# A change to a kernel

A Trainium2 kernel in raw Bass. Each change is traced through the code before it is run; then its result is given, and at the end why.

## The inputs

From the reference program:

~~~python
kernel_name = 'mk_adaln_ffn_d2_seqx_r4_fa6ca3'
~~~

The reference program's inputs, by name, type and shape:

~~~text
x: float32 [4, 512, 512]
cond_2048: float32 [4, 512]
L0_cond_W_ih: float32 [512, 1536]
L0_cond_W_hh: float32 [512, 1536]
L0_cond_b_ih: float32 [1536]
L0_cond_b_hh: float32 [1536]
L0_ffn_weight: float32 [512, 512]
L0_ffn_lora_A: float32 [8, 16, 512]
L0_ffn_lora_B: float32 [8, 512, 16]
L0_ffn_router_w: float32 [8, 512]
L1_ffn_gate_w: float32 [8, 512]
L1_ffn_gate_b: float32 [8]
L1_ffn_w1: float32 [8, 1024, 512]
L1_ffn_b1: float32 [8, 1024]
L1_ffn_w2: float32 [8, 512, 512]
L1_ffn_b2: float32 [8, 512]
~~~

## The kernel

This version passes the check below. Parts that the changes do not touch are left out, as marked.

~~~python
import numpy as np
import concourse.bass as bass
from concourse import mybir
from contextlib import ExitStack
F32 = mybir.dt.float32
F16 = mybir.dt.float16
I32 = mybir.dt.int32
U32 = mybir.dt.uint32
ACT = mybir.ActivationFunctionType
ALU = mybir.AluOpType
B, T, D = 4, 512, 512
P = 128
K = D // P
TB = 64
NB = T // TB
N = B * TB
G3 = 3 * K
E = 8
RANK = 16
HALF = (K * 2 * D + K * D) // 2
HEAD = 12
ITERS = 4
STEPS = (TB - HEAD) // ITERS
CHUNK = 512
CONV = 2 * 2 * HALF // CHUNK
TT = N // P
LORA_SCALE = 32.0 / RANK
AS, WS = 16.0, 64.0
PS = AS * WS
# ... lines 30 to 42 stand in the diff
    return [flat[s * len(flat) // STEPS:(s + 1) * len(flat) // STEPS] for s in range(STEPS)]
# ... lines 44 to 50 stand in the diff
        def sb(name, shape, dt):
            return ctx.enter_context(nc.sbuf_tensor(name, shape, dt))
        def pb(name):
# ... lines 54 to 56 left out
        whh = sb("whh", [P, 2, K, 3 * D], F16)
        wih = sb("wih", [P, 2, K, 3 * D], F16)
        wm = sb("wm", [P, 2, 2, 2, HALF], F16)
        wbase = sb("wbase", [P, 2, K, D], F16)
        wla = sb("wla", [P, 2, K, P], F16)
        wlb = sb("wlb", [P, 2, D], F16)
        gm = sb("gm", [P, 2, B, K, D], F16)
        wr = sb("wr", [P, K, E], F32)
# ... lines 65 to 72 stand in the diff
        bh = sb("bh", [P, G3], F32)
# ... lines 74 to 82 stand in the diff
        hxs = sb("hxs", [P, 2, K, N], F16)
# ... lines 84 to 91 stand in the diff
        ys = sb("ys", [P, 2, 2, N], F16)
        h = sb("h", [P, K, B], F32)
        hs = sb("hs", [P, K, 2, B], F16)
        part = sb("part", [P, 3, K, B], F32)
        pre = sb("pre", [P, 3, K, B], F32)
        rg = sb("rg", [P, K, B], F32)
        zg = sb("zg", [P, K, B], F32)
        ng = sb("ng", [P, K, B], F32)
        rn = sb("rn", [P, K, B], F32)
        na = sb("na", [P, K, B], F32)
        dh = sb("dh", [P, K, B], F32)
        zd = sb("zd", [P, K, B], F32)
        lg = sb("lg", [P, TT, E], F32)
        top = sb("top", [P, TT, E], F32)
        tix = sb("tix", [P, TT, E], U32)
        tif = sb("tif", [P, TT, 2], F32)
# ... lines 108 to 114 stand in the diff
        st_lb = x1[:, 2:4, :].rearrange("p k n -> p (k n)")
        flat = wb[:, :, :].rearrange("p e n -> p (e n)").rearrange("p (a n) -> p a n", n=D)
        g_in, g_w1, g_i1, g_t = (flat[:, i] for i in range(4))
        flat2 = x1[:, :, :].rearrange("p k n -> p (k n)").rearrange("p (a n) -> p a n", n=D)
        g_i0, g_w0 = flat2[:, 0], flat2[:, 1]
        g_int = hx[:, 0:2, :].rearrange("p k n -> p (k n)").bitcast(I32)
        g_a = hx[:, 2:4, :].rearrange("p k n -> p (k n)")
        bank_g = [pb(f"bank_g{i}") for i in range(3)]
        bank_gi = pb("bank_gi")
        bank_acc = [pb(f"bank_acc{i}") for i in range(2)]
# ... lines 125 to 131 stand in the diff
            if e < 6:
                return bank_gi[:, (e - 4) * N:(e - 3) * N]
            return bank_g[1][:, (e - 6) * N:(e - 5) * N]
        names = """
            const_in bias_in wih_in whh_in l0_in x_in xres_in grid_in
# ... lines 137 to 145 stand in the diff
        S = {n: sem(n) for n in names}
        stage_in = [sem("stage_in_a"), sem("stage_in_b")]
        stored = [sem("stored_a"), sem("stored_b")]
        w_in = [sem("w_in_a"), sem("w_in_b")]
        passed = {e.engine: sem(f"passed_{n}") for n, e in (("dve", nc.vector), ("pool", nc.gpsimd))}
        block = ctx.enter_context(nc.Block())
        TOP_CHAIN = 11
        GRU_CHAIN = 8
# ... lines 154 to 159 stand in the diff
        def apart(engine):
            engine.sem_inc(passed[engine.engine], 1)
        @block.sync
        def _(sp):
# ... lines 164 to 176 stand in the diff
            sp.wait_ge(S["x_split"], 1)
            sp.dma_start(xc[:, :, :], x[1]).then_inc(S["x_in"], 16)
            sp.wait_ge(S["weights_split"], 3)
            def load_half(n, par):
                sp.dma_start(wm32[0][:, par * HALF:(par + 1) * HALF],
                             w_moe[bass.ds(n, 1)] if not isinstance(n, int) else w_moe[n:n + 1]
# ... lines 183 to 185 left out
            def pair(it, more):
                for q in range(4):
                    if q == 0:
                        sp.wait_ge(S["grid_chain"], it * GRID_CHAIN + 1)
# ... lines 190 to 193 left out
                    sp.wait_ge(S["moe_lo"], (it * 4 + (q + 1)) * (HALF // CHUNK))
                    dst = scratch[bass.ds(n, 1)] if not isinstance(n, int) else scratch[n:n + 1]
                    sp.dma_start(dst, wm[:, 1, q % 2]).then_inc(stored[q % 2], 16)
                    if more or q < 2:
                        load_half(it * 4 + (q + 2), q % 2)
            with sp.Fori(0, ITERS - 1) as it:
                pair(it, True)
            pair(ITERS - 1, False)
            for par in range(2):
# ... lines 203 to 213 stand in the diff
                        sp.dma_start(wm[:, e].rearrange("p h l n -> p h (l n)"),
                                     experts[bass.ds(it * 2 + e, 1)]).then_inc(w_in[e], 16)
                with sp.Fori(0, ITERS) as it:
                    loads(it)
# ... lines 218 to 226 stand in the diff
            mm = nc.tensor.matmul
            def gru(t, wb_f=None):
                pe.wait_ge(S["h_ready"], t + 1)
                for g in (0, 2, 1):
                    if g == 1 and wb_f is not None:
                        pe.wait_ge(S["wb_dve"], wb_f + 1)
                    for j in range(K):
                        col = (g * K + j) * P
                        for k in range(K):
                            for w in range(2):
                                last = mm(pg[g][:, j], whh[:, w, k, col:col + P], hs[:, k],
                                          start=(k == 0 and w == 0), stop=(k == K - 1 and w == 1))
                    last.then_inc(S["gates_mm"], 1)
            def gi_piece(m, bank, done, j):
                k, w, a = GI[j]
                if j == 0 and not (isinstance(done, int) and done <= 0):
                    pe.wait_ge(S["gi_done"], done)
                lhs = wih[:, w, k, m * P:(m + 1) * P] if isinstance(m, int) else wih[:, w, k, bass.ds(m * P, P)]
                i = mm(bank[:, 0:N], lhs, xs[:, a, k], start=(j == 0), stop=(j == len(GI) - 1))
                if j == len(GI) - 1:
                    i.then_inc(S["gi_mm"], 1)
            def up_piece(f, it, i, j):
                half, k, w, a = UP[j]
                e, tile = i // K, i % K
                if j == 0:
                    if tile == 0:
                        pe.wait_ge(w_in[e], (f * ITERS + it + 1) * 16)
                    if i == 0:
                        pe.wait_ge(S["sample_lo"], f + 1)
                        pe.wait_ge(S["wb_act"], f * 2 + 2)
# ... lines 257 to 263 left out
            def down_piece(f, it, i, j):
                hh, w, a = DOWN[j]
# ... lines 266 to 268 left out
                at = K * 2 * D + tile * D + hh * P
                r = mm(bank_acc[hh // 2][:, (hh % 2) * N:(hh % 2 + 1) * N],
                       wm[:, e, at // HALF, w, at % HALF:at % HALF + P], ys[:, i % 2, a],
# ... lines 272 to 336 stand in the diff
                    if gru_on:
# ... lines 338 to 343 stand in the diff
                        if gru_on:
                            gru(g * TB + it * STEPS + (HEAD + s), f if ffn_on and s == 0 else None)
                        for kind, i, j in slots[s]:
# ... lines 347 to 353 stand in the diff
                                down_piece(f, it, i, j)
            pe.wait_ge(S["x_split"], 1)
            pe.wait_ge(S["weights_split"], 1)
            for m in range(G3):
# ... lines 358 to 371 stand in the diff
            def run(dst, src, func, **kw):
                return nc.scalar.activation(dst, src, func, **kw)
            def gru_r(t):
                act.wait_ge(S["r_pre"], t + 1)
                run(rg[:, :, :], pre[:, 0], ACT.Sigmoid, scale=1 / PS).then_inc(S["r_done"], 1)
            def gru_nz(t):
                act.wait_ge(S["n_pre"], t + 1)
                run(ng[:, :, :], na[:, :, :], ACT.Tanh, scale=1 / PS).then_inc(S["n_done"], 1)
                act.wait_ge(S["z_pre"], t + 1)
                run(zg[:, :, :], pre[:, 1], ACT.Sigmoid, scale=1 / PS).then_inc(S["z_done"], 1)
# ... lines 382 to 391 stand in the diff
                if not isinstance(chunk, int) or chunk:
                    act.wait_ge(S["gi_mm"], chunk * G3)
# ... lines 394 to 406 stand in the diff
                    act.wait_ge(S["h_kept"], f * TB + TB)
                    run(hx[:, :, :], hf[:, :, :, :].rearrange("p k b t -> p k (b t)"), ACT.Copy).then_inc(S["hx_copied"], 1)
                    act.wait_ge(S["hx_copied"], f + 1)
                    act.wait_ge(S["down_mm"], f * 32 + LEAD)
                    run(hxs[:, 0], hx[:, :, :], ACT.Copy).then_inc(S["h_hi"], 1)
                if s in (1, 8):
# ... lines 413 to 435 stand in the diff
                run(ys[:, i % 2, 0], lin[:, i % 2], ACT.Copy).then_inc(S["y_hi"], 1)
            def tile_end(f, it, i):
                act.wait_ge(S["up_mm"], f * 32 + it * 8 + (i + 1))
                act.wait_ge(S["y_done"], f * 32 + it * 8 + (i + FREE))
                run(glu[:, i % 2], bank_up[i % 2][:, 0:N], ACT.Sigmoid, scale=1.702 / PS,
                    bias=b1sig[:, bass.ds(it * 2 + i // K, 1), i % K]).then_inc(S["sig_done"], 1)
            def blk(g, gru_on, ffn_on, gi_on):
                f = g - 1
                for s in range(HEAD):
                    if gru_on:
                        gru_r(g * TB + s)
                    if ffn_on:
                        head_mid(s, f)
                    if gru_on:
                        gru_nz(g * TB + s)
                    if ffn_on:
# ... lines 452 to 457 stand in the diff
                    for s in range(STEPS):
                        t = g * TB + it * STEPS + (HEAD + s)
                        if gru_on:
                            gru_r(t)
                        if ffn_on and s:
                            for i in ups[s - 1]:
                                tile_mid(f, it, i)
                        if gru_on:
                            gru_nz(t)
                        if ffn_on:
# ... lines 468 to 474 stand in the diff
                                    moe_hi(it, c)
                    assert not ups[STEPS - 1]
            def moe_hi(it, c):
# ... lines 478 to 483 left out
                run(wm[:, 1, q % 2, 0, at:at + CHUNK], wm32[0][:, (q % 2) * HALF + at:(q % 2) * HALF + at + CHUNK],
                    ACT.Copy, scale=WS).then_inc(S["moe_hi"], 1)
# ... lines 486 to 488 left out
            run(wih_f[:, 0], wm32[0], ACT.Copy, scale=WS).then_inc(S["setup_act"], 1)
            x_hi(0)
# ... lines 491 to 497 stand in the diff
            run(wlb[:, 0], st_lb, ACT.Copy, scale=WS).then_inc(S["setup_act"], 1)
            act.wait_ge(S["setup_dve"], 8)
# ... lines 500 to 507 stand in the diff
            V = nc.vector
            tt_, ts_, stt_ = V.tensor_tensor, V.tensor_scalar, V.scalar_tensor_tensor
            def gru(t, base, static=False):
# ... lines 511 to 515 left out
                col = bass.ds(base, 1) if not isinstance(base, int) else slice(base, base + 1)
# ... lines 517 to 520 left out
                tt_(pre[:, 0], pg[0][:, :, 1], part[:, 0], ALU.add).then_inc(S["r_pre"], 1)
# ... lines 522 to 526 left out
                tt_(na[:, :, :], rn[:, :, :], gates(2), ALU.add).then_inc(S["n_pre"], 1)
                dve.wait_ge(S["gates_mm"], t * 3 + 3)
                link(tt_(part[:, 1], pg[1][:, :, 0], gates(1), ALU.add))
                tt_(pre[:, 1], pg[1][:, :, 1], part[:, 1], ALU.add).then_inc(S["z_pre"], 1)
# ... lines 531 to 538 left out
                tt_(hs[:, :, 1], h[:, :, :], hs[:, :, 0], ALU.subtract).then_inc(S["h_ready"], 1)
                assert n[0] == GRU_CHAIN, n
            def x_lo(chunk):
                dve.wait_ge(S["x_hi"], chunk + 1)
                stt_(xs[:, 1], xc[:, :, :], AS, xs[:, 0], ALU.mult, ALU.subtract).then_inc(S["x_split"], 1)
            def top_a(which, f):
                n = [0]
                base = (f * 2 + which) * TOP_CHAIN
                def link(i):
                    n[0] += 1
                    i.then_inc(S["top_chain"], 1)
                    dve.wait_ge(S["top_chain"], base + n[0])
                dve.wait_ge(S["router_mm"], f * 2 + which + 1)
# ... lines 552 to 563 left out
                tt_(tdf[:, :, 1:2], top[:, :, 1:2], top[:, :, 0:1], ALU.subtract).then_inc(S["top_diff"], 1)
                assert n[0] == 7
            def top_b(which, f):
                n = [7]
                base = (f * 2 + which) * TOP_CHAIN
                def link(i):
                    n[0] += 1
                    i.then_inc(S["top_chain"], 1)
                    dve.wait_ge(S["top_chain"], base + n[0])
                dve.wait_ge(S["top_prob"], f * 2 + which + 1)
                for tt in range(TT):
# ... lines 575 to 580 stand in the diff
                    dve.wait_ge(S["h_hi"], f + 1)
                    tt_(hxs[:, 1], hx[:, :, :], hxs[:, 0], ALU.subtract).then_inc(S["h_lo"], 1)
                if s in (1, 8):
# ... lines 584 to 610 stand in the diff
                dve.wait_ge(S["up_mm"], f * 32 + it * 8 + (i + 1))
                dve.wait_ge(S["y_lo"], f * 32 + it * 8 + (i + FREE))
                if i == 0:
                    dve.wait_ge(S["wb_act"], f * 2 + 2)
                    dve.wait_ge(S["wb_dve"], f + 1)
                dve.wait_ge(S["sig_done"], f * 32 + it * 8 + (i + 1))
                stt_(lin[:, i % 2], bank_up[i % 2][:, N:2 * N], b1s[:, bass.ds(e, 1), 1, i % K],
                     wb[:, bass.ds(e, 1)], ALU.add, ALU.mult)
                stt_(glu[:, i % 2], bank_up[i % 2][:, 0:N], b1s[:, bass.ds(e, 1), 0, i % K],
                     glu[:, i % 2], ALU.add, ALU.mult).then_inc(S["act_done"], 1)
            def moe_lo(it, c):
# ... lines 622 to 625 left out
                stt_(wm[:, 1, q % 2, 1, at:at + CHUNK], wm32[0][:, (q % 2) * HALF + at:(q % 2) * HALF + at + CHUNK],
                     WS, wm[:, 1, q % 2, 0, at:at + CHUNK], ALU.mult, ALU.subtract).then_inc(S["moe_lo"], 1)
            def blk(g, gru_on, ffn_on, gi_on):
                f = g - 1
                if gru_on:
                    dve.wait_ge(S["gi_done"], g * G3 + G3)
                for s in range(HEAD):
                    if gru_on:
                        gru(g * TB + s, (g % 2) * TB + s)
                    if ffn_on:
                        head(s, f)
                    if gi_on and s == 3:
                        x_lo(g + 1)
                slots = PAIR if ffn_on and gi_on else PAIR_FFN if ffn_on else ONLY_GI
                ups = ended(slots, "up")
                with dve.Fori(0, ITERS) as it:
                    for s in range(STEPS):
                        if gru_on:
                            gru(g * TB + it * STEPS + (HEAD + s), (g % 2) * TB + it * STEPS + (HEAD + s))
                        if ffn_on:
                            for i in ups[s]:
                                tile(f, it, i)
                        else:
                            for c in range(CONV):
                                if c * STEPS // CONV == s:
                                    moe_lo(it, c)
                if ffn_on:
                    dve.wait_ge(S["down_mm"], f * 32 + (32 + LEAD))
                    for q in range(2):
                        v = x1[:, 2 * q:2 * q + 2, :].rearrange("p k n -> p (k n)")
                        stt_(v, bank_acc[q][:, :], 1 / PS, v, ALU.mult, ALU.add).then_inc(S["final_done"], 1)
# ... lines 657 to 667 left out
            step(ts_(b1sig[:, :, :], b1s[:, :, 0], 1.702, None, ALU.mult))
            step(ts_(b1s[:, :, 1], b1s[:, :, 1], 1.0, None, ALU.add))
            step(ts_(b1s[:, :, :, :], b1s[:, :, :, :], PS, None, ALU.mult))
            step(ts_(bg16[:, :], bg16[:, :], AS, None, ALU.mult))
            step(ts_(h[:, :, :], h[:, :, :], AS, None, ALU.mult))
            dve.wait_ge(S["setup_act"], 1)
            stt_(wih_f[:, 1], wm32[0], WS, wih_f[:, 0], ALU.mult, ALU.subtract).then_inc(S["weights_split"], 1)
            x_lo(0)
# ... lines 676 to 681 stand in the diff
                 ALU.mult, ALU.subtract)
# ... lines 683 to 692 stand in the diff
            Q = nc.gpsimd
            def keep(t, col):
                pool.wait_ge(S["h_ready"], t + 2)
                apart(pool)
                dst = hf[:, :, :, col:col + 1] if isinstance(col, int) else hf[:, :, :, bass.ds(col, 1)]
                Q.tensor_copy(dst, h[:, :, :]).then_inc(S["h_kept"], 1)
            def grid_op(j, it):
# ... lines 700 to 705 left out
                ts, tt, cp = Q.tensor_scalar, Q.tensor_tensor, Q.tensor_copy
# ... lines 707 to 746 left out
            def tile_y(f, it, i):
                pool.wait_ge(S["act_done"], f * 32 + it * 8 + (i + 1 + LEAD))
                Q.tensor_tensor(lin[:, i % 2], glu[:, i % 2], lin[:, i % 2], ALU.mult).then_inc(S["y_done"], 1)
                pool.wait_ge(S["y_hi"], f * 32 + it * 8 + (i + 1))
                Q.tensor_tensor(ys[:, i % 2, 1], lin[:, i % 2], ys[:, i % 2, 0], ALU.subtract).then_inc(S["y_lo"], 1)
            def blk(g, gru_on, ffn_on, gi_on):
                f = g - 1
                for s in range(HEAD):
                    if ffn_on and s == 0:
# ... lines 756 to 764 stand in the diff
                    for s in range(STEPS):
                        if gru_on:
                            keep(g * TB + it * STEPS + (HEAD + s), it * STEPS + (HEAD + s))
                        if ffn_on:
                            for i in ups[s]:
                                tile_y(f, it, i)
                        else:
                            for j in range(s * OPS, (s + 1) * OPS):
                                grid_op(j, it)
            for n in ("act_done", "y_done", "y_lo", "down_mm"):
                Q.sem_inc(S[n], LEAD)
            Q.sem_inc(S["grid_chain"], 1)
# ... lines 777 to 789 stand in the diff
    import concourse.bacc as _bacc
    from concourse import mybir as _mybir
    from concourse.bass_utils import run_bass_kernel_spmd as _run
    a = {k: _np.asarray(v) for k, v in inputs.items()}
    eye = _np.eye(P, dtype=_np.float32)
    def rows(w):
        return w.reshape(-1, P, w.shape[-1]).transpose(1, 0, 2)
    w1 = a["L1_ffn_w1"].reshape(E, D, 2, D).transpose(0, 3, 2, 1)
# ... lines 798 to 800 left out
    b1 = a["L1_ffn_b1"].reshape(E, K, P, 2).transpose(2, 0, 3, 1)
    arrays = {
# ... lines 803 to 808 left out
        "b_hh": a["L0_cond_b_hh"].reshape(G3, P).T,
        "w_base": rows(a["L0_ffn_weight"].T).reshape(P, -1),
        "lora_a": rows(a["L0_ffn_lora_A"].reshape(E * RANK, D).T).reshape(P, -1),
        "lora_b": a["L0_ffn_lora_B"].transpose(0, 2, 1).reshape(E * RANK, D),
        "w_router": rows(a["L0_ffn_router_w"].T),
        "w_gate": rows(a["L1_ffn_gate_w"].T),
        "b_gate": a["L1_ffn_gate_b"].reshape(1, E),
        "w_moe": moe,
# ... lines 817 to 823 stand in the diff
    }
    arrays = {k: _np.ascontiguousarray(v) for k, v in arrays.items()}
# ... lines 826 to 828 left out
    out = nc.dram_tensor("out", (NB, P, K, N), F32, kind="ExternalOutput").ap()
# ... lines 830 to 833 left out
~~~

## The check

Each version is built for the chip and then run in the instruction-level simulator with its race detector on. The run must end, and the outputs must be finite and agree with the reference within bounds. A version can fail by a data race, a semaphore race, a deadlock, NaN or inf, wrong values, a read of memory that it has not written, or a refusal by the build. The simulator fills memory that was never written with NaN and refuses most reads of bytes that still belong to an earlier tile.

## Change 1, to the kernel above

~~~diff
--- before.py
+++ after.py
@@ -30,13 +30,16 @@
 YS = AS / (PS * PS)
 LEAD = 8
 FREE = LEAD - 1
-ORDER = [("up", 0), ("up", 1), ("down", 0), ("up", 2), ("down", 1), ("gi", 0), ("up", 3), ("down", 2),
-         ("up", 4), ("down", 3), ("gi", 1), ("up", 5), ("down", 4), ("up", 6), ("down", 5), ("up", 7),
-         ("down", 6), ("gi", 2), ("down", 7)]
+ORDER = [("up", 0), ("up", 1), ("down", 0), ("up", 2), ("down", 1), ("up", 3), ("down", 2), ("gi", 0),
+         ("up", 4), ("down", 3), ("up", 5), ("down", 4), ("up", 6), ("down", 5), ("up", 7),
+         ("down", 6), ("gi", 1), ("down", 7)]
+GI_PAIR = 2
+GI_HEAD = {5: (0, 1), 9: (2, 3)}
 PARTS = ((0, 0), (1, 0), (0, 1))
 UP = [(half, k, w, a) for half in range(2) for k in range(K) for w, a in PARTS]
 DOWN = [(h, w, a) for h in range(K) for w, a in PARTS]
 GI = [(k, w, a) for k in range(K) for w, a in PARTS]
+BASE = [(o, k, w, a) for o in range(K) for k in range(K) for w, a in PARTS]
 SIZE = {"up": len(UP), "down": len(DOWN), "gi": len(GI)}
 def pieces(kinds):
     flat = [(kind, i, j) for kind, i in ORDER if kind in kinds for j in range(SIZE[kind])]
@@ -44,7 +47,7 @@
 def ended(slots, kind):
     return [[i for k, i, j in slot if k == kind and j == SIZE[kind] - 1] for slot in slots]
 def adaln_ffn_kernel(nc, x, h0, grid, w_ih, w_hh, b_ih, b_hh, w_base, lora_a, lora_b, w_router,
-                     w_gate, b_gate, w_moe, b1, b2, ident, sel_rank, sel_all, iota_e, iota_f, out):
+                     w_gate, b_gate, w_moe, b1, b2, ident, sel_all, iota_e, iota_f, out):
     scratch = nc.dram_tensor("moe_split", (2 * E, P, 2, HALF), F16).ap()
     ctx = ExitStack()
     with ctx:
@@ -65,8 +68,7 @@
         wg = sb("wg", [P, K, E], F32)
         bg16 = sb("bg16", [P, E], F32)
         idt = sb("idt", [P, P], F32)
-        selr = sb("selr", [E, P], F32)
-        sela = sb("sela", [E, E, P], F32)
+        sela = sb("sela", [E, E, P], F16)
         iote = sb("iote", [P, E], F32)
         iotf = sb("iotf", [P, 2 * K], F32)
         bi = sb("bi", [P, G3], F32)
@@ -74,9 +76,10 @@
         bn = sb("bn", [P, K, B], F32)
         b1s = sb("b1s", [P, E, 2, K], F32)
         b1sig = sb("b1sig", [P, E, K], F32)
-        b2s = sb("b2s", [E, D], F32)
+        b2s = sb("b2s", [E, 2, D], F16)
         gi = sb("gi", [P, G3, B, 2 * TB], F32)
         xc = sb("xc", [P, K, N], F32)
+        xr = sb("xr", [P, K, N], F32)
         xs = sb("xs", [P, 2, K, N], F16)
         hf = sb("hf", [P, K, B, TB], F32)
         hx = sb("hx", [P, K, N], F32)
@@ -84,8 +87,7 @@
         x1 = sb("x1", [P, K, N], F32)
         x1s = sb("x1s", [P, 2, K, N], F16)
         wb = sb("wb", [P, E, N], F32)
-        wx = sb("wx", [P, N], F32)
-        axw = sb("axw", [P, N], F32)
+        axw = sb("axw", [P, TT, E, RANK], F32)
         axs = sb("axs", [P, 2, N], F16)
         glu = sb("glu", [P, 2, N], F32)
         lin = sb("lin", [P, 2, N], F32)
@@ -108,7 +110,9 @@
         tdf = sb("tdf", [P, TT, 2], F32)
         tpr = sb("tpr", [P, TT, 2], F32)
         tw = sb("tw", [P, 3, TT, E], F32)
-        wt = sb("wt", [E, N], F32)
+        wt = sb("wt", [E, 2, N], F16)
+        sela32 = hf[0:E].rearrange("p k b t -> p (k b t)").rearrange("p (e n) -> p e n", n=P)
+        b2f = hx[0:E, 0:2, :].rearrange("p k n -> p (k n)")
         wm32 = [wm[:, i].rearrange("p a b n -> p (a b n)").bitcast(F32) for i in range(2)]
         st_base = wb[:, :, :].rearrange("p e n -> p (e n)")
         st_la = x1[:, 0:2, :].rearrange("p k n -> p (k n)")
@@ -125,7 +129,9 @@
         bank_up = [pb(f"bank_up{i}") for i in range(2)]
         pg = [b[:, 0:K * 2 * B].rearrange("p (j s b) -> p j s b", s=2, b=B) for b in bank_g]
         p_log = bank_gi[:, 0:TT * E].rearrange("p (t e) -> p t e", e=E)
-        p_wt = bank_gi[0:E, N:2 * N]
+        p_wt = bank_acc[0][0:E, 0:N]
+        p_ax = bank_acc[0][:, 0:N].rearrange("p (t e r) -> p t e r", e=E, r=RANK)
+        gi_bank = (bank_gi, bank_acc[1])
         def p_wb(e):
             if e < 4:
                 return bank_up[e // 2][:, (e % 2) * N:(e % 2 + 1) * N]
@@ -137,9 +143,9 @@
             setup_dve setup_act weights_split moe_lo moe_hi
             h_ready gates_mm r_pre n_pre z_pre r_done n_done z_done gru_chain h_kept
             x_hi x_split gi_mm gi_done
-            hx_copied h_hi h_lo router_mm top_diff top_prob dense_w top_chain wt_mm wt_done
-            ax_mm wx_done axw_done ax_hi ax_lo l0_mm x1_done x1_hi x1_lo
-            sample_mm sample_done sample_hi sample_lo wb_mm wb_act wb_dve
+            hx_copied h_hi h_lo router_mm top_diff top_prob dense_w top_chain
+            axw_done axt_mm ax_hi ax_lo l0_mm x1_done x1_hi x1_lo
+            sample_mm sample_done sample_hi sample_lo wt_mm wt_hi wt_lo wb_mm wb_act wb_dve
             up_mm sig_done act_done y_done y_hi y_lo down_mm final_done out_stored
             grid_chain grid_done
         """.split()
@@ -154,6 +160,8 @@
         GRID_CHAIN = 11 + 7 * K
         OPS = GRID_CHAIN // STEPS
         assert OPS * STEPS == GRID_CHAIN
+        GI0 = sum(len(tiles) for tiles in GI_HEAD.values())
+        assert GI0 + ITERS * GI_PAIR == G3
         PAIR = pieces(("up", "down", "gi"))
         PAIR_FFN = pieces(("up", "down"))
         ONLY_GI = pieces(("gi",))
@@ -164,13 +172,13 @@
             sp.dma_start(wm32[0], w_ih).then_inc(S["wih_in"], 16)
             sp.dma_start(xc[:, :, :], x[0]).then_inc(S["x_in"], 16)
             for dst, src in ((bi[:, :], b_ih), (bh[:, :], b_hh), (h[:, :, :], h0),
-                             (b1s[:, :, :, :], b1), (b2s[:, :], b2),
+                             (b1s[:, :, :, :], b1), (b2f, b2),
                              (bg16[:, :], b_gate.to_broadcast([P, E]))):
                 sp.dma_start(dst, src).then_inc(S["bias_in"], 16)
             sp.dma_start(wm32[1], w_hh).then_inc(S["whh_in"], 16)
             for dst, src in ((st_base, w_base), (st_la, lora_a), (st_lb, lora_b)):
                 sp.dma_start(dst, src).then_inc(S["l0_in"], 16)
-            for dst, src in ((idt[:, :], ident), (selr[:, :], sel_rank), (sela[:, :, :], sel_all),
+            for dst, src in ((idt[:, :], ident), (sela32[:, :, :], sel_all),
                              (iote[:, :], iota_e), (iotf[:, :], iota_f), (wr[:, :, :], w_router),
                              (wg[:, :, :], w_gate)):
                 sp.dma_start(dst, src).then_inc(S["const_in"], 16)
@@ -203,11 +211,11 @@
                 sp.wait_ge(stored[par], 16 * E + 16)
             experts = scratch.rearrange("(e h) p l n -> e p h (l n)", h=2)
             def ffn_block(f, x_next):
+                src = x[f:f + 1] if isinstance(f, int) else x[bass.ds(f, 1)]
+                sp.dma_start(xr[:, :, :], src).then_inc(S["xres_in"], 16)
                 if x_next:
-                    sp.dma_start(xc[:, :, :], x[bass.ds((f + 2) % NB, 1)]).then_inc(S["x_in"], 16)
-                    sp.wait_ge(S["x_split"], f + 3)
-                src = x[f:f + 1] if isinstance(f, int) else x[bass.ds(f, 1)]
-                sp.dma_start(xc[:, :, :], src).then_inc(S["xres_in"], 16)
+                    sp.wait_ge(S["x_split"], f + 2)
+                    sp.dma_start(xc[:, :, :], x[bass.ds(f + 2, 1)]).then_inc(S["x_in"], 16)
                 def loads(it):
                     for e in range(2):
                         sp.wait_ge(S["down_mm"], f * 32 + it * 8 + K * (e + 1))
@@ -218,9 +226,10 @@
                 sp.wait_ge(S["final_done"], f * 2 + 2)
                 dst = out[f:f + 1] if isinstance(f, int) else out[bass.ds(f, 1)]
                 sp.dma_start(dst, x1[:, :, :]).then_inc(S["out_stored"], 16)
-            with sp.Fori(0, NB - 1) as f:
+            with sp.Fori(0, NB - 2) as f:
                 ffn_block(f, True)
-            ffn_block(NB - 1, False)
+            for f in (NB - 2, NB - 1):
+                ffn_block(f, False)
             sp.wait_ge(S["out_stored"], 16 * NB + 16)
         @block.tensor
         def _(pe):
@@ -272,65 +281,78 @@
                        start=False, stop=False, skip_group_check=True)
                 if j == len(DOWN) - 1:
                     r.then_inc(S["down_mm"], 1)
+            def base(f, first, last_):
+                if first == 0:
+                    pe.wait_ge(S["h_lo"], f + 1)
+                for o, k, w, a in BASE[first:last_]:
+                    mm(bank_up[o // 2][:, (o % 2) * N:(o % 2 + 1) * N], wbase[:, w, k, o * P:(o + 1) * P], hxs[:, a, k],
+                       start=(o % 2 == 0 and k == 0 and w == 0 and a == 0), stop=False, skip_group_check=True)
+            def sample(first, last_):
+                for l in range(first, last_):
+                    for b in range(B):
+                        dst = bank_acc[l // 2][:, (l % 2) * N + b * TB:(l % 2) * N + (b + 1) * TB]
+                        for k in range(K):
+                            for w, a in PARTS:
+                                i = mm(dst, gm[:, w, b, k, l * P:(l + 1) * P], x1s[:, a, k, b * TB:(b + 1) * TB],
+                                       start=(k == 0 and w == 0 and a == 0), stop=(k == K - 1 and a == 1))
+                i.then_inc(S["sample_mm"], 1)
+            def logits(w):
+                for tt in range(TT):
+                    for k in range(K):
+                        i = mm(p_log[:, tt], hx[:, k, tt * P:(tt + 1) * P], w[:, k], start=(k == 0), stop=(k == K - 1))
+                i.then_inc(S["router_mm"], 1)
             def head(s, f, t):
                 if s == 1:
                     pe.wait_ge(S["hx_copied"], f + 1)
+                    pe.wait_ge(S["h_lo"], f + 1)
                     for tt in range(TT):
                         for k in range(K):
-                            last = mm(p_log[:, tt], hx[:, k, tt * P:(tt + 1) * P], wr[:, k], start=(k == 0), stop=(k == K - 1))
-                    last.then_inc(S["router_mm"], 1)
-                if s in (3, 10):
-                    which = int(s == 10)
-                    pe.wait_ge(S["dense_w"], f * 2 + which + 1)
+                            for w, a in PARTS:
+                                mm(bank_acc[0][:, tt * P:(tt + 1) * P], hxs[:, a, k, tt * P:(tt + 1) * P], wla[:, w, k],
+                                   start=(k == 0 and w == 0 and a == 0), stop=(k == K - 1 and a == 1))
+                    logits(wr)
+                if s == 2:
+                    base(f, 0, 24)
+                if s == 3:
+                    pe.wait_ge(S["axw_done"], f + 1)
                     for tt in range(TT):
-                        last = mm(bank_gi[0:E, N + tt * P:N + (tt + 1) * P], tw[:, 2, tt], idt[:, :], start=True, stop=True)
-                    last.then_inc(S["wt_mm"], 1)
+                        i = mm(bank_acc[1][:, tt * P:(tt + 1) * P], axw[:, tt].rearrange("p e r -> p (e r)"), idt[:, :],
+                               start=True, stop=True)
+                    i.then_inc(S["axt_mm"], 1)
+                    base(f, 24, 40)
                 if s == 4:
-                    pe.wait_ge(S["wt_done"], f * 2 + 1)
-                    mm(bank_acc[0][:, 0:N], selr[:, :], wt[:, :], start=True, stop=True)
-                    pe.wait_ge(S["h_lo"], f + 1)
-                    for k in range(K):
-                        for w, a in PARTS:
-                            last = mm(bank_acc[0][:, N:2 * N], wla[:, w, k], hxs[:, a, k],
-                                      start=(k == 0 and w == 0 and a == 0), stop=(k == K - 1 and a == 1))
-                    last.then_inc(S["ax_mm"], 1)
-                if s == 5:
+                    base(f, 40, len(BASE))
                     pe.wait_ge(S["ax_lo"], f + 1)
                     for o in range(K):
-                        dst = bank_up[o // 2][:, (o % 2) * N:(o % 2 + 1) * N]
-                        for k in range(K):
-                            for w, a in PARTS:
-                                mm(dst, wbase[:, w, k, o * P:(o + 1) * P], hxs[:, a, k],
-                                   start=(k == 0 and w == 0 and a == 0), stop=False)
                         for w, a in PARTS:
-                            last = mm(dst, wlb[:, w, o * P:(o + 1) * P], axs[:, a], start=False, stop=(a == 1))
-                    last.then_inc(S["l0_mm"], 1)
+                            i = mm(bank_up[o // 2][:, (o % 2) * N:(o % 2 + 1) * N], wlb[:, w, o * P:(o + 1) * P], axs[:, a],
+                                   start=False, stop=(a == 1), skip_group_check=True)
+                    i.then_inc(S["l0_mm"], 1)
+                if s == 6:
+                    pe.wait_ge(S["x1_lo"], f + 1)
+                    sample(0, 2)
                 if s == 7:
-                    pe.wait_ge(S["x1_lo"], f + 1)
-                    for l in range(K):
-                        for b in range(B):
-                            dst = bank_acc[l // 2][:, (l % 2) * N + b * TB:(l % 2) * N + (b + 1) * TB]
-                            for k in range(K):
-                                for w, a in PARTS:
-                                    last = mm(dst, gm[:, w, b, k, l * P:(l + 1) * P], x1s[:, a, k, b * TB:(b + 1) * TB],
-                                              start=(k == 0 and w == 0 and a == 0), stop=(k == K - 1 and a == 1))
-                    last.then_inc(S["sample_mm"], 1)
+                    sample(2, 4)
                 if s == 8:
-                    pe.wait_ge(S["sample_done"], f + 1)
+                    pe.wait_ge(S["sample_done"], f * 2 + 2)
+                    logits(wg)
+                if s == 10:
+                    pe.wait_ge(S["dense_w"], f * 2 + 2)
                     for tt in range(TT):
-                        for k in range(K):
-                            last = mm(p_log[:, tt], hx[:, k, tt * P:(tt + 1) * P], wg[:, k], start=(k == 0), stop=(k == K - 1))
-                    last.then_inc(S["router_mm"], 1)
+                        i = mm(p_wt[:, tt * P:(tt + 1) * P], tw[:, 2, tt], idt[:, :], start=True, stop=True)
+                    i.then_inc(S["wt_mm"], 1)
                 if s == 11:
-                    pe.wait_ge(S["wt_done"], f * 2 + 2)
-                    for hh in range(K):
-                        mm(bank_acc[hh // 2][:, (hh % 2) * N:(hh % 2 + 1) * N], b2s[:, hh * P:(hh + 1) * P], wt[:, :],
-                           start=(hh % 2 == 0), stop=False, skip_group_check=True)
+                    pe.wait_ge(S["wt_lo"], f + 1)
                     for e in range(E):
                         if e == 6 and t is not None:
                             pe.wait_ge(S["z_pre"], t + 1)
-                        last = mm(p_wb(e), sela[:, e], wt[:, :], start=True, stop=True)
-                    last.then_inc(S["wb_mm"], 1)
+                        for a in range(2):
+                            i = mm(p_wb(e), sela[:, e], wt[:, a], start=(a == 0), stop=(a == 1))
+                    i.then_inc(S["wb_mm"], 1)
+                    for hh in range(K):
+                        for w, a in PARTS:
+                            mm(bank_acc[hh // 2][:, (hh % 2) * N:(hh % 2 + 1) * N], b2s[:, w, hh * P:(hh + 1) * P], wt[:, a],
+                               start=(hh % 2 == 0 and w == 0 and a == 0), stop=False, skip_group_check=True)
             def blk(g, gru_on, ffn_on, gi_on):
                 f = g - 1
                 for s in range(HEAD):
@@ -338,6 +360,14 @@
                         gru(g * TB + s)
                     if ffn_on:
                         head(s, f, g * TB + s if gru_on else None)
+                    if gi_on and s in GI_HEAD:
+                        if s == 5:
+                            pe.wait_ge(S["x_split"], g + 2)
+                        for q, m in enumerate(GI_HEAD[s]):
+                            if q == 1 and ffn_on:
+                                pe.wait_ge(S["ax_lo" if s == 5 else "sample_done"], f + 1 if s == 5 else f * 2 + 2)
+                            for j in range(len(GI)):
+                                gi_piece(m, gi_bank[q], g * G3 + (m + G3 - q), j)
                 slots = PAIR if ffn_on and gi_on else PAIR_FFN if ffn_on else ONLY_GI
                 with pe.Fori(0, ITERS) as it:
                     for s in range(STEPS):
@@ -347,7 +377,7 @@
                             if kind == "gi":
                                 if ffn_on and i == 0 and j == 0:
                                     pe.wait_ge(S["wb_dve"], f + 1)
-                                gi_piece(it * 3 + i, bank_gi, g * G3 + it * 3 + (i + G3), j)
+                                gi_piece(it * GI_PAIR + (GI0 + i), bank_gi, g * G3 + it * GI_PAIR + (G3 + GI0 + i), j)
                             if kind == "up":
                                 up_piece(f, it, i, j)
                             if kind == "down":
@@ -358,14 +388,14 @@
                 for j in range(len(GI)):
                     gi_piece(m, (bank_gi, bank_acc[0])[m % 2], m - 1, j)
             pe.wait_ge(S["weights_split"], 2)
-            pe.wait_ge(S["const_in"], 16 * 7)
+            pe.wait_ge(S["const_in"], 16 * 6)
             pe.wait_ge(S["bias_in"], 16 * 6)
-            pe.wait_ge(S["setup_act"], 3)
             blk(0, True, False, True)
             pe.wait_ge(S["weights_split"], 4)
             pe.wait_ge(S["grid_done"], 1)
-            with pe.Fori(1, NB) as g:
+            with pe.Fori(1, NB - 1) as g:
                 blk(g, True, True, True)
+            blk(NB - 1, True, True, False)
             blk(NB, False, True, False)
         @block.scalar
         def _(act):
@@ -382,10 +412,9 @@
             def gi_out(m, bank, chunk, col):
                 act.wait_ge(S["gi_mm"], chunk * G3 + (m + 1))
                 src = bank[:, 0:N].rearrange("p (b t) -> p b t", t=TB)
-                if isinstance(m, int) and isinstance(col, int):
-                    dst, bias = gi[:, m, :, col:col + TB], bi[:, m:m + 1]
-                else:
-                    dst, bias = gi[:, bass.ds(m, 1), :, bass.ds(col, TB)], bi[:, bass.ds(m, 1)]
+                dst = gi[:, m:m + 1] if isinstance(m, int) else gi[:, bass.ds(m, 1)]
+                dst = dst[:, :, :, col:col + TB] if isinstance(col, int) else dst[:, :, :, bass.ds(col, TB)]
+                bias = bi[:, m:m + 1] if isinstance(m, int) else bi[:, bass.ds(m, 1)]
                 run(dst, src, ACT.Identity, bias=bias).then_inc(S["gi_done"], 1)
             def x_hi(chunk):
                 act.wait_ge(S["x_in"], (chunk + 1) * 16)
@@ -394,13 +423,9 @@
                 run(xs[:, 0], xc[:, :, :], ACT.Copy, scale=AS).then_inc(S["x_hi"], 1)
             def head_mid(s, f):
                 if s == 5:
-                    act.wait_ge(S["axw_done"], f + 1)
-                    run(axs[:, 0], axw[:, :], ACT.Copy).then_inc(S["ax_hi"], 1)
-                if s == 6:
                     act.wait_ge(S["x1_done"], f * 2 + 2)
                     run(x1s[:, 0], x1[:, :, :], ACT.Copy, scale=AS).then_inc(S["x1_hi"], 1)
-                if s == 8:
-                    act.wait_ge(S["sample_done"], f + 1)
+                if s == 9:
                     run(hxs[:, 0], hx[:, :, :], ACT.Copy).then_inc(S["sample_hi"], 1)
             def head_end(s, f):
                 if s == 0:
@@ -413,23 +438,22 @@
                     which = int(s == 8)
                     act.wait_ge(S["top_diff"], f * 2 + which + 1)
                     run(tpr[:, :, :], tdf[:, :, :], ACT.Sigmoid, scale=1 / AS).then_inc(S["top_prob"], 1)
-                if s in (3, 10):
-                    which = int(s == 10)
-                    act.wait_ge(S["wt_mm"], f * 2 + which + 1)
-                    run(wt[:, :], p_wt, ACT.Copy).then_inc(S["wt_done"], 1)
-                if s == 4:
-                    act.wait_ge(S["ax_mm"], f + 1)
-                    run(wx[:, :], bank_acc[0][:, 0:N], ACT.Copy, scale=LORA_SCALE / WS).then_inc(S["wx_done"], 1)
-                if s == 7:
-                    act.wait_ge(S["sample_mm"], f + 1)
-                    for q in range(2):
-                        i = run(hx[:, 2 * q:2 * q + 2, :].rearrange("p k n -> p (k n)"), bank_acc[q][:, :], ACT.Copy, scale=1 / WS)
-                    i.then_inc(S["sample_done"], 1)
+                if s == 3:
+                    act.wait_ge(S["axt_mm"], f + 1)
+                    run(axs[:, 0], bank_acc[1][:, 0:N], ACT.Copy, scale=LORA_SCALE / WS).then_inc(S["ax_hi"], 1)
+                if s in (6, 7):
+                    q = s - 6
+                    act.wait_ge(S["sample_mm"], f * 2 + (q + 1))
+                    run(hx[:, 2 * q:2 * q + 2, :].rearrange("p k n -> p (k n)"), bank_acc[q][:, :], ACT.Copy,
+                        scale=1 / WS).then_inc(S["sample_done"], 1)
+                if s == 10:
+                    act.wait_ge(S["wt_mm"], f + 1)
+                    run(wt[:, 0], p_wt, ACT.Copy, scale=AS).then_inc(S["wt_hi"], 1)
                 if s == 11:
                     act.wait_ge(S["wb_mm"], f + 1)
                     for q in range(2):
                         run(wb[:, 2 * q:2 * q + 2, :].rearrange("p k n -> p (k n)"), bank_up[q][:, :], ACT.Copy,
-                            scale=YS).then_inc(S["wb_act"], 1)
+                            scale=YS / AS).then_inc(S["wb_act"], 1)
             def tile_mid(f, it, i):
                 act.wait_ge(S["y_done"], f * 32 + it * 8 + (i + 1 + LEAD))
                 act.wait_ge(S["down_mm"], f * 32 + it * 8 + (i + FREE))
@@ -452,6 +476,9 @@
                         head_end(s, f)
                     if gi_on and s == 2:
                         x_hi(g + 1)
+                    if gi_on and s in GI_HEAD:
+                        for q, m in enumerate(GI_HEAD[s]):
+                            gi_out(m, gi_bank[q], g + 1, ((g + 1) % 2) * TB)
                 slots = PAIR if ffn_on and gi_on else PAIR_FFN if ffn_on else ONLY_GI
                 ups, gis = ended(slots, "up"), ended(slots, "gi")
                 with act.Fori(0, ITERS) as it:
@@ -468,7 +495,7 @@
                             for i in ups[s]:
                                 tile_end(f, it, i)
                         for q in gis[s]:
-                            gi_out(it * 3 + q, bank_gi, g + 1, ((g + 1) % 2) * TB)
+                            gi_out(it * GI_PAIR + (GI0 + q), bank_gi, g + 1, ((g + 1) % 2) * TB)
                         if not ffn_on:
                             for c in range(CONV):
                                 if c * STEPS // CONV == s:
@@ -491,7 +518,9 @@
             act.wait_ge(S["whh_in"], 16)
             run(whh_f[:, 0], wm32[1], ACT.Copy, scale=WS).then_inc(S["setup_act"], 1)
             act.wait_ge(S["bias_in"], 16 * 6)
-            run(b2s[:, :], b2s[:, :], ACT.Copy, scale=PS).then_inc(S["setup_act"], 1)
+            run(b2s[:, 0], b2f, ACT.Copy, scale=WS).then_inc(S["setup_act"], 1)
+            act.wait_ge(S["const_in"], 16 * 6)
+            run(sela[:, :, :], sela32[:, :, :], ACT.Copy)
             act.wait_ge(S["l0_in"], 48)
             run(wbase[:, 0].rearrange("p k n -> p (k n)"), st_base, ACT.Copy, scale=WS)
             run(wla[:, 0].rearrange("p k n -> p (k n)"), st_la, ACT.Copy, scale=WS)
@@ -500,8 +529,9 @@
             for m in range(G3):
                 gi_out(m, (bank_gi, bank_acc[0])[m % 2], 0, 0)
             blk(0, True, False, True)
-            with act.Fori(1, NB) as g:
+            with act.Fori(1, NB - 1) as g:
                 blk(g, True, True, True)
+            blk(NB - 1, True, True, False)
             blk(NB, False, True, False)
         @block.vector
         def _(dve):
@@ -575,6 +605,10 @@
                     for c in range(2):
                         link(ts_(tw[:, c, tt], iote[:, :], tif[:, tt, c:c + 1], tpr[:, tt, c:c + 1], ALU.is_equal, ALU.mult))
                 tt_(tw[:, 2], tw[:, 0], tw[:, 1], ALU.add).then_inc(S["dense_w"], 1)
+                if not which:
+                    dve.wait_ge(S["dense_w"], f * 2 + 1)
+                    tt_(axw[:, :, :, :], p_ax, tw[:, 2].unsqueeze(3).to_broadcast([P, TT, E, RANK]),
+                        ALU.mult).then_inc(S["axw_done"], 1)
                 assert n[0] == TOP_CHAIN
             def head(s, f):
                 if s == 0:
@@ -584,27 +618,29 @@
                     top_a(int(s == 8), f)
                 if s in (2, 9):
                     top_b(int(s == 9), f)
+                if s == 3:
+                    dve.wait_ge(S["ax_hi"], f + 1)
+                    stt_(axs[:, 1], bank_acc[1][:, 0:N], LORA_SCALE / WS, axs[:, 0], ALU.mult, ALU.subtract).then_inc(S["ax_lo"], 1)
                 if s == 4:
-                    dve.wait_ge(S["wx_done"], f + 1)
-                    tt_(axw[:, :], bank_acc[0][:, N:2 * N], wx[:, :], ALU.mult).then_inc(S["axw_done"], 1)
-                if s == 5:
                     dve.wait_ge(S["l0_mm"], f + 1)
                     dve.wait_ge(S["xres_in"], f * 16 + 16)
                     dve.wait_ge(S["out_stored"], f * 16 + 16)
                     for q in range(2):
                         sl = slice(2 * q, 2 * q + 2)
                         stt_(x1[:, sl, :].rearrange("p k n -> p (k n)"), bank_up[q][:, :], 1 / PS,
-                             xc[:, sl, :].rearrange("p k n -> p (k n)"), ALU.mult, ALU.add).then_inc(S["x1_done"], 1)
-                if s == 6:
+                             xr[:, sl, :].rearrange("p k n -> p (k n)"), ALU.mult, ALU.add).then_inc(S["x1_done"], 1)
+                if s == 5:
                     dve.wait_ge(S["x1_hi"], f + 1)
                     stt_(x1s[:, 1], x1[:, :, :], AS, x1s[:, 0], ALU.mult, ALU.subtract).then_inc(S["x1_lo"], 1)
                 if s == 10:
+                    dve.wait_ge(S["wt_hi"], f + 1)
+                    stt_(wt[:, 1], p_wt, AS, wt[:, 0], ALU.mult, ALU.subtract).then_inc(S["wt_lo"], 1)
                     dve.wait_ge(S["sample_hi"], f + 1)
                     tt_(hxs[:, 1], hx[:, :, :], hxs[:, 0], ALU.subtract).then_inc(S["sample_lo"], 1)
                 if s == 11:
                     dve.wait_ge(S["wb_mm"], f + 1)
-                    ts_(wb[:, 4:6, :].rearrange("p k n -> p (k n)"), bank_gi[:, :], YS, None, ALU.mult)
-                    ts_(wb[:, 6:8, :].rearrange("p k n -> p (k n)"), bank_g[1][:, :], YS, None,
+                    ts_(wb[:, 4:6, :].rearrange("p k n -> p (k n)"), bank_gi[:, :], YS / AS, None, ALU.mult)
+                    ts_(wb[:, 6:8, :].rearrange("p k n -> p (k n)"), bank_g[1][:, :], YS / AS, None,
                         ALU.mult).then_inc(S["wb_dve"], 1)
             def tile(f, it, i):
                 e = it * 2 + i // K
@@ -676,6 +712,8 @@
             dve.wait_ge(S["setup_act"], 2)
             stt_(whh_f[:, 1], wm32[1], WS, whh_f[:, 0], ALU.mult, ALU.subtract).then_inc(S["weights_split"], 1)
             step(V.tensor_copy(hs[:, :, 0], h[:, :, :]))
+            dve.wait_ge(S["setup_act"], 3)
+            stt_(b2s[:, 1], b2f, WS, b2s[:, 0], ALU.mult, ALU.subtract)
             tt_(hs[:, :, 1], h[:, :, :], hs[:, :, 0], ALU.subtract).then_inc(S["h_ready"], 1)
             dve.wait_ge(S["setup_act"], 4)
             stt_(wbase[:, 1].rearrange("p k n -> p (k n)"), st_base, WS, wbase[:, 0].rearrange("p k n -> p (k n)"),
@@ -683,10 +721,11 @@
             stt_(wla[:, 1].rearrange("p k n -> p (k n)"), st_la, WS, wla[:, 0].rearrange("p k n -> p (k n)"),
                  ALU.mult, ALU.subtract).then_inc(S["weights_split"], 1)
             stt_(wlb[:, 1], st_lb, WS, wlb[:, 0], ALU.mult, ALU.subtract).then_inc(S["weights_split"], 1)
-            dve.wait_ge(S["const_in"], 16 * 7)
+            dve.wait_ge(S["const_in"], 16 * 6)
             blk(0, True, False, True)
-            with dve.Fori(1, NB) as g:
+            with dve.Fori(1, NB - 1) as g:
                 blk(g, True, True, True)
+            blk(NB - 1, True, True, False)
             blk(NB, False, True, False)
         @block.gpsimd
         def _(pool):
@@ -756,9 +795,6 @@
                         pool.wait_ge(S["hx_copied"], f + 1)
                     if gru_on:
                         keep(g * TB + s, s)
-                    if ffn_on and s == 4:
-                        pool.wait_ge(S["ax_hi"], f + 1)
-                        Q.tensor_tensor(axs[:, 1], axw[:, :], axs[:, 0], ALU.subtract).then_inc(S["ax_lo"], 1)
                 slots = PAIR if ffn_on and gi_on else PAIR_FFN if ffn_on else ONLY_GI
                 ups = ended(slots, "up")
                 with pool.Fori(0, ITERS) as it:
@@ -777,13 +813,14 @@
             Q.sem_inc(S["out_stored"], 16)
             for s in stored:
                 Q.sem_inc(s, 16)
-            pool.wait_ge(S["const_in"], 16 * 7)
+            pool.wait_ge(S["const_in"], 16 * 6)
             pool.wait_ge(S["weights_split"], 4)
             blk(0, True, False, True)
             pool.wait_ge(S["grid_chain"], ITERS * GRID_CHAIN + 1)
             Q.tensor_copy(g_a[:, 0:1], g_a[:, 1:2]).then_inc(S["grid_done"], 1)
-            with pool.Fori(1, NB) as g:
+            with pool.Fori(1, NB - 1) as g:
                 blk(g, True, True, True)
+            blk(NB - 1, True, True, False)
             blk(NB, False, True, False)
 def kernel(**inputs):
     import numpy as _np
@@ -817,7 +854,6 @@
         "b1": b1,
         "b2": a["L1_ffn_b2"],
         "ident": eye,
-        "sel_rank": _np.repeat(eye[:E, :E], RANK, axis=1),
         "sel_all": _np.repeat(eye[:E, :E], P, axis=1).reshape(E, E, P),
         "iota_e": _np.broadcast_to(_np.arange(E, dtype=_np.float32), (P, E)),
         "iota_f": (_np.arange(2 * D, dtype=_np.float32) % D - _np.repeat([0, 1], D)).astype(_np.float32).reshape(2 * K, P).T,
~~~

### Trace

1. Hunks in order.
- ORDER drops one gi, and GI_PAIR, GI_HEAD and BASE appear. `sel_rank` goes.
- `sela` and `b2s` become F16 pairs, `xr` is new, `wx` goes, `axw` is [P,TT,E,RANK], and `wt` is a hi/lo F16 pair.
- `sela32` aliases `hf`, and `b2f` aliases `hx`. `p_wt` and `p_ax` lie in bank_acc[0]. `gi_bank` is (bank_gi, bank_acc[1]).
- Semaphores `wt_done`, `ax_mm`, `wx_done` go; `axt_mm`, `wt_hi`, `wt_lo` come. `const_in` now counts 6.
- SP: `xr` load, and x prefetch by `f + 2`.
- PE: base, sample and logits helpers, the head rearranged, and GI_HEAD pieces at s=5 and s=9.
- ACT, DVE and Pool: matching head changes, setup of the new operands, and blk(7) peeled without gi.

2. Slot counts. GI0 = 4, and 4 + 4*2 = 12 = G3, so the assert holds. PAIR has 192 + 96 + 24 = 312 pieces, which is 24 per slot. Slot 12 holds gi 1 and down 7, so `ups[12]` is empty. PAIR_FFN has 288: slot 12 starts at 265 and up 7 ends at 263, so it is empty there too. Both closed by arithmetic.

3. Setup aliases. Can Pool overwrite `sela32` (`hf`) early? `keep(0)` waits `h_ready` 2, which follows DVE's `dve.wait_ge(S["setup_act"], 4)`. The ACT copy of sela precedes the wlb copy that increments to 4, and ScalarE is strict FIFO.
- `b2f` lies in the grid area of `hx`. Pool waits `weights_split` 4, after DVE's `stt_(b2s[:, 1], b2f, ...)`.
- PE reads sela and b2s only after `weights_split` 4.
- `const_in` has six DMAs, hence 96; `bias_in` still has six.

4. x loads. Setup loads chunks 0 and 1; f=0 waits `x_split` 2 (chunk 1 split) and loads chunk 2, reaching `x_in` 48, the value `x_hi(2)` wants. f=5 loads chunk 7, used by blk(6). f=6 and 7 load none, and blk(7) has gi off. `xr` is rewritten only after `final_done` of the previous f, later on DVE than its read. No cycle appears.

5. Scales. wt is scaled by 16 and b2s by 64, product 1024 = PS. wb uses `YS / AS`. x1 and axs keep their former scales. Values agree.

6. Base accumulation. BASE starts only for even o; the first_mm of o=0 clears bank_up[0], so o=1 overwrites where bits are clear. Index 24 is o=2, which starts bank_up[1]. The LoRA pieces use start=False. Earlier bank_up reads precede `h_lo`, through the `down_mm` wait in ACT's h_hi. This agrees with the PSUM page of the Trainium skill: first_mm clears a whole bank's bits.

7. bank_acc across the head.
- s=1 p_ax follows `h_lo`, which on DVE comes after `final_done`.
- s=5 q=1 writes bank_acc[1] after `ax_lo`, so the ax_hi and ax_lo reads are finished.
- s=7 sample(2,4) rewrites bank_acc[1]: is gi_out(1) finished? PE's gru at s=7 waits `h_ready` from DVE gru(6), which needs ACT's r_done of step 6, queued after the s=5 gi_out calls. Ordered.
- s=9 q=1 waits `sample_done` 2f+2, covering ACT's read.
- s=11 b2 matmuls follow gi_out(3) by the same chain through step 10, and p_wt's readers finish before `wt_lo`.

8. bank_gi across the head, first half. At s=1 `logits(wr)` writes p_log, columns 0..15 of bank_gi. The s=5 q=0 piece overwrites columns 0..255. DVE's top_a(0) read precedes `axw_done`, which PE waits on at s=3. Closed.

9. bank_gi, second half. At s=8 PE runs `logits(wg)` into p_log and increments `router_mm` to 2f+2. DVE reads the logits in `top_a(int(s == 8), f)`, after `dve.wait_ge(S["router_mm"], f * 2 + which + 1)`. The reading lines 552 to 563 are left out, but p_log is the buffer that this wait guards. At s=9 PE issues gi_piece(2, bank_gi, ...), start=True, over columns 0..255. What orders it after the DVE read?

10. Waits for g=1, f=0.
- PE after logits: gru(64+9) waits `h_ready` 74. The setup increment is 1 and gru(t) raises it to t+2, so 74 is given by gru(72), which is s=8.
- DVE issues `gru(g * TB + s, ...)` before `head(s, f)`, so that increment comes before top_a(1), not after.
- `head(9)` on PE does nothing.
- The q=0 gi_piece waits `gi_done` at 12 + (2 + 12 - 0) = 26, met by ACT's gi_out(0) and gi_out(1) at s=5.
- The extra `sample_done` wait is under `q == 1`, and was already satisfied before s=8's logits.

Thus no PE wait lies between the s=8 logits and the s=9 matmul that depends on top_a(1).

11. Could gru on PE supply an edge? Its matmuls wait only on `h_ready` when `wb_f` is None. It puts 96 small matmuls in between, which is time and not order. `dense_w` 2f+2 and `wb_dve` are waited on only at s=10 and later. The s=5 chain through r_done reaches back only to ACT's earlier step. The pair is unordered: a TensorE write and a VectorE read in the same bank and the same columns. The PSUM page says such accesses must be semaphore-guarded by bank. The same happens for g=1 to 6; blk(0) has no ffn and blk(7) no gi.

12. Remaining places. The s=11 p_wb(4) and p_wb(5) in bank_gi follow gi_out(2) by the step-10 chain. p_wb(6) and p_wb(7) wait `z_pre`. Loop gi pieces wait `wb_dve` and the full previous `gi_done`. axs and wt reuse across f is ordered through h_ready and wt_mm. GpSimd gains no PSUM operand, and the removed ax_lo on Pool moves to DVE, which may read bank_acc[1]. xs reuse is held by `gi_mm` at chunk*12, with 12 increments per chunk. No deadlock appears.

13. Weighing. Layout, counts, scales and waits agree everywhere except the s=9 overwrite of p_log, missing an edge on every schedule. Timing may leave the values right, yet the race detector should report the unordered bank_gi pair first, in blk(1). The forecast is a data race; the remaining doubt is the unprinted read in top_a.

Verdict before the run: it fails with a data race (chance of passing: 9 in 100).

### Result

The version failed with a data race.

~~~text
PsumBankConflict: PSUM bank conflict (core 0): PE WRITE(bank_gi) and the earlier DVE READ(bank_gi) both use PSUM bank 3, partitions 0-31, and nothing orders them: the earlier instruction is DVE instruction #1084 and engine PE is only synchronized with DVE instructions through #1083.
Prior Instruction I-13770 : DVE TensorTensor wait:S[router_mm]>=R[DVE_tmp_13767] out=[dt.float32@lg_set:[[16, 128], [1, 16]]] in=[dt.float32@bank_gi_set:[[512, 128], [1, 16]], dt.float32@bg16_set:[[8, 128], [0, 2], [1, 8]]] op=AluOpType.add  update:S[top_chain]++1
Current Instruction I-4443 :  PE Matmult wait:S[gi_done]>=R[PE_tmp_4440] out=[dt.float32@bank_gi_set:[[512, 128], [1, 256]]] in=[dt.float16@xs_set:[[2048, 128], [1, 256]], dt.float16@wih_set+256:[[12288, 128], [1, 128]]] start_tensor_calc=True stop_tensor_calc=False tile_size=(128, 128) tile_position=(0, 0) 
~~~

## Trying a fix

Steps 9 to 11 found it: `PE WRITE(bank_gi)`, I-4443, is the s=9 `gi_piece` with output width 256; `DVE READ(bank_gi)`, I-13770 or #1084, is the `router_mm` add in top_a(1), past the synchronized #1083. PE must wait for `top_diff` at 2f+2.

~~~diff
--- before.py
+++ after.py
@@ -365,4 +365,6 @@
                             pe.wait_ge(S["x_split"], g + 2)
                         for q, m in enumerate(GI_HEAD[s]):
+                            if q == 0 and s == 9 and ffn_on:
+                                pe.wait_ge(S["top_diff"], f * 2 + 2)
                             if q == 1 and ffn_on:
                                 pe.wait_ge(S["ax_lo" if s == 5 else "sample_done"], f + 1 if s == 5 else f * 2 + 2)
~~~

The logits read enters `top_chain`, and `top_diff` follows it on DVE, so its count of 2f+2 covers the read. DVE issues top_a(1) before gru(9) and needs only PE's earlier logits, so no cycle forms. The next increment needs PE's next router matmuls, after this wait. The s=5 piece already follows `axw_done`. The main doubt is a second fault hidden among the many rearranged bank and operand reuses. Chance of passing: 84 in 100.

The patched version passed the check.

The run confirms that the `top_diff` wait orders the s=9 piece after `top_a(1)`, and the check found no second fault behind the first; the patched version was not run on a chip. It cures the fault and keeps both head hoists. What it gives up is overlap: piece m=2 can no longer run beside the logits work in `top_a(1)`.

## Why change 1 failed

The rule is on the Trainium skill's PSUM page: a TensorE write and a VectorE read of one bank and quadrant need a semaphore between them. In the kernel before change 1 no gi piece stood in the head; the loop's first one waits `wb_dve`, which DVE raises long after `top_a(1)`. That page says an overlap raises `PSUM_COLLISION`; a read that comes late would get overwritten logits, so a run on a chip can go wrong (not tried).

The trace in hindsight. Steps 9 to 11 decided it, with the right pair and missing edge. Recounted, `h_ready` 74 from `gru(72)`, `gi_done` 26, 96 matmuls, and 312 and 288 pieces all hold. Step 1 is false in "`sela` and `b2s` become F16 pairs": `sela` is one F16 array, `[E, E, P]`; of these two just `b2s` gains a hi/lo axis. Step 9 rested on left-out lines for the read of `p_log`; the message's DVE add, waiting on `router_mm`, settles it. The patched version's pass supports the layout, scale and count checks of the other steps in the simulator.

To carry over. When matmuls move earlier into a PSUM bank that another engine still reads, check that each such matmul comes after a PE wait that only the finished read can lead to, directly or through other engines; a wait placed only before a later piece in another bank does not cover it. An increment issued just before the read does not order that read.
